# A change to a kernel

A Trainium2 kernel in Tile for eight cores. Each change is traced through the code before it is run; then its result is given, and at the end why.

## The inputs

From the reference program:

~~~python
kernel_name = 'mk_conv_preact_d1_conv_nchw256_d2cb5a'
_drawn_inputs = setup_float32
def setup_float32(seed: int = 0):
    np.random.seed(seed)
    _w = jnp.asarray
    def _rec_inputs():
        import jax
        import jax.numpy as jnp
        _gk = jax.random.key(0)
        x = -0.0003957 + 1 * jax.random.normal(jax.random.fold_in(_gk, 1), (16, 256, 56, 56), jnp.float32)
        return x
    x = _rec_inputs()
    def _L0_conv_setup():
        import jax, jax.numpy as jnp
        import numpy as np
        DIM, K, B, H, W = (256, 7, 16, 56, 56)
        EPS = 1e-05
        def _conv(x, w, pad, groups=1):
            return jax.lax.conv_general_dilated(x, w, window_strides=(1, 1), padding=[(pad, pad), (pad, pad)], dimension_numbers=('NCHW', 'OIHW', 'NCHW'), feature_group_count=groups)
        def _bn(x, g, b, m, v):
            scale = g / jnp.sqrt(v + EPS)
            bias = b - m * scale
            return x * scale[None, :, None, None] + bias[None, :, None, None]
        def _silu(x):
            return x * jax.nn.sigmoid(x)
        key = jax.random.key(0)
        ks = jax.random.split(key, 12)
        f = lambda k_, shp, s=0.05: jax.random.normal(k_, shp, jnp.float32) * s
        d = {'x': jax.random.normal(ks[0], (B, DIM, H, W), jnp.float32), 'w3': f(ks[1], (DIM, DIM, 3, 3)), 'g1': 1.0 + f(ks[2], (DIM,)), 'b1': f(ks[3], (DIM,)), 'm1': f(ks[4], (DIM,)), 'v1': jax.random.uniform(ks[4], (DIM,), jnp.float32) + 0.5, 'w1': f(ks[5], (DIM, DIM, 1, 1)), 'g2': 1.0 + f(ks[6], (DIM,)), 'b2': f(ks[7], (DIM,)), 'm2': f(ks[8], (DIM,)), 'v2': jax.random.uniform(ks[8], (DIM,), jnp.float32) + 0.5, 'dw7': f(ks[9], (DIM, 1, 7, 7)), 'dwk': f(ks[10], (DIM, 1, K, K)), 'g3': 1.0 + f(ks[11], (DIM,)), 'b3': f(ks[11], (DIM,)), 'm3': f(ks[11], (DIM,)), 'v3': jax.random.uniform(ks[11], (DIM,), jnp.float32) + 0.5}
        return d
    _L0_conv_all = _L0_conv_setup()
    _L0_conv_in = {k: v for k, v in _L0_conv_all.items() if k in ('w3', 'g1', 'b1', 'm1', 'v1', 'w1', 'g2', 'b2', 'm2', 'v2', 'dw7', 'dwk', 'g3', 'b3', 'm3', 'v3', )}
    del _L0_conv_all
    return {
        "x": x,
        "L0_conv_w3": _L0_conv_in["w3"],
        "L0_conv_g1": _L0_conv_in["g1"],
        "L0_conv_b1": _L0_conv_in["b1"],
        "L0_conv_m1": _L0_conv_in["m1"],
        "L0_conv_v1": _L0_conv_in["v1"],
        "L0_conv_w1": _L0_conv_in["w1"],
        "L0_conv_g2": _L0_conv_in["g2"],
        "L0_conv_b2": _L0_conv_in["b2"],
        "L0_conv_m2": _L0_conv_in["m2"],
        "L0_conv_v2": _L0_conv_in["v2"],
        "L0_conv_dw7": _L0_conv_in["dw7"],
        "L0_conv_dwk": _L0_conv_in["dwk"],
        "L0_conv_g3": _L0_conv_in["g3"],
        "L0_conv_b3": _L0_conv_in["b3"],
        "L0_conv_m3": _L0_conv_in["m3"],
        "L0_conv_v3": _L0_conv_in["v3"],
    }
def setup_float32(seed=0):
    import zlib
    import numpy as np
    out = dict(_drawn_inputs(seed))
    spreads = {}
    factors = {'L0_conv_b1': 3.752,
     'L0_conv_m1': 3.216,
     'L0_conv_g2': 3.666,
     'L0_conv_b2': 3.26,
     'L0_conv_m2': 3.269,
     'L0_conv_b3': 3.17,
     'L0_conv_m3': 3.018}
    for name, (base, spread) in spreads.items():
        noise = np.random.default_rng([zlib.crc32(name.encode()), seed]).standard_normal(out[name].shape)
        drawn = base * np.exp(spread * noise) if base else spread * noise
        out[name] = jnp.asarray(drawn.astype(out[name].dtype))
    for name, factor in factors.items():
        out[name] = (out[name] * factor).astype(out[name].dtype)
    return out
def setup_inputs():
    return {k: jnp.asarray(v).astype(jnp.bfloat16) for k, v in setup_float32(0).items()}
~~~

## The kernel

This version passes the check below.

~~~python
import concourse.tile as tile
from concourse import mybir, bass
from concourse.libnrt import PhysicalAddress
from concourse.masks import make_identity
from concourse.replica_groups import get_dma_mask_from_physical, logical_to_physical_core_id
BF = mybir.dt.bfloat16
F32 = mybir.dt.float32
HF = mybir.dt.float16
ET = mybir.EngineType
AF = mybir.ActivationFunctionType
ALU = mybir.AluOpType
HW = 3136
W = 56
PW = 62
NB = 7
BW = NB * W
CHUNKS = [[(0, 2), (2, 2), (4, 2), (6, 1)]] * 2 + [[(0, 1), (1, 2), (3, 2), (5, 2)], [(k, 1) for k in range(7)]]
WARM = 20
HALVES = [(0, 0), (0, 1), (1, 0), (2, 1), (2, 2)]
PAR = ["g1", "b1", "m1", "v1", "g2", "b2", "m2", "v2", "g3", "b3", "m3", "v3"]
GI = [[3, -2, -2, 1, 1, 0], [0, -2, 2, 2, -2, 0], [0, -2, -2, 4, 4, 12]]
def input_shard_spec():
    return {"x": (("core_a", "core_b", "hbm"), None, None, None)}
def arm_route(arm):
    rank = arm.logical % 8
    lead = (arm.logical - rank) % 128
    pd = logical_to_physical_core_id(lead, arm.node_id_4, trn_type="TRN2")
    mask = get_dma_mask_from_physical(arm.pa.phys, pd)
    while bin(mask).count("1") > 8:
        mask &= mask - 1
    return rank, PhysicalAddress.from_phys(pd), mask
def kernel(tc, ins, outs):
    nc = tc.nc
    out = outs[0]
    x = ins["x"]
    p_ = {k[len("L0_conv_"):]: v for k, v in ins.items() if k.startswith("L0_conv_")}
    outv = out.rearrange("n c h w -> n c (h w)")
    xv = x.rearrange("n (b p) h w -> p n b (h w)", p=128)
    units = [(i, b) for i in range(2) for b in range(2)]
    NC, NU = 4, 4
    parts = {(u, c): 2 if (u, c) in HALVES else 1 for u, cs in enumerate(CHUNKS) for c in range(len(cs))}
    width = {k: CHUNKS[k[0]][k[1]][1] * 8 * W // parts[k] for k in parts}
    gat = {(*k, h): nc.dram_tensor(f"gat{k[0]}{k[1]}{h}", [8, 128, width[k]], BF, kind="Internal")
           for k in parts for h in range(parts[k])}
    Z = nc.dram_tensor("ztab", [256, 147], BF, kind="Internal")
    with tc.sbuf_pool(name="const", bufs=1) as cp, \
            tc.sbuf_pool(name="stacks", bufs=2) as sp, \
            tc.sbuf_pool(name="small", bufs=4) as wp, \
            tc.sbuf_pool(name="evp", bufs=8) as ep, \
            tc.sbuf_pool(name="late1", bufs=1) as lp1, \
            tc.sbuf_pool(name="late", bufs=2) as lp, \
            tc.sbuf_pool(name="reps", bufs=2) as rp, \
            tc.psum_pool(name="psd", bufs=2) as psd, \
            tc.psum_pool(name="psw", bufs=2) as psw:
        xt = {u: cp.tile([128, HW], BF, name=f"xt{u[0]}{u[1]}") for u in units}
        xn = cp.tile([128, 14, NB, PW], BF, name="xn")
        Vb = [cp.tile([128, 6, 58, 14], HF, name=f"V{b}") for b in range(3)]
        V = {(0, 0): Vb[0], (0, 1): Vb[1], (1, 0): Vb[2], (1, 1): Vb[0]}
        wU = cp.tile([128, 2, 2, 3, 6, 128], HF, name="wU")
        wD = cp.tile([112, 32, 8, 56], BF, name="wD")
        dpl = [cp.tile([128, 6, 28, 14], HF, name=f"dpl{h}") for h in range(2)]
        d4 = cp.tile([128, 3, 392], HF, name="d4")
        tt = cp.tile([128, 6, 392], HF, name="tt")
        par = cp.tile([128, 12, 2], BF, name="par")
        Dn = cp.tile([128, 8, BW], BF, name="Dn")
        setup = tc.sbuf_pool(name="setup", bufs=1)
        su = setup.__enter__()
        idn = su.tile([128, 3, 6, 128], HF, name="idn")
        first = tc.sbuf_pool(name="first", bufs=1)
        su0 = first.__enter__()
        kn = su0.tile([128, 2, 2, 49], BF, name="kn")
        kz = su0.tile([128, 2, 147], BF, name="kz")
        ident = su0.tile([128, 128], BF, name="ident")
        w3r = [p.tile([128, 2304], BF, name=f"w3r{m}") for m, p in enumerate((su0, su))]
        w1r = [p.tile([128, 256], BF, name=f"w1r{m}") for m, p in enumerate((su0, su))]
        half = HW // 2
        def load_params(eng, qs, ns=range(3)):
            for n in ns:
                for q in qs:
                    eng.dma_start(out=par[:, 4 * n + q, :], in_=p_[PAR[4 * n + q]].rearrange("(b p) -> p b", p=128))
        order = tc.manual_schedule(engines={ET.SP, ET.PE, ET.DVE, ET.Activation, ET.Pool})
        order.__enter__()
        nc.scalar.dma_start(out=xt[0, 0][:, 0:half], in_=xv[:, 0, 0, 0:half])
        nc.scalar.dma_start(out=xt[0, 0][:, half:HW], in_=xv[:, 0, 0, half:HW])
        load_params(nc.sync, (3, 0), range(2))
        for n, k in enumerate(("dw7", "dwk")):
            nc.sync.dma_start(out=kn[:, n], in_=p_[k].rearrange("(b p) o kh kw -> p b (o kh kw)", p=128))
        nc.sync.dma_start(out=w3r[0][:], in_=p_["w3"][0:128].rearrange("o i kh kw -> o (i kh kw)"))
        nc.sync.dma_start(out=w1r[0][:], in_=p_["w1"][0:128].rearrange("o i kh kw -> o (i kh kw)"))
        make_identity(nc, ident[:])
        load_params(nc.gpsimd, (3, 0), [2])
        G = cp.tile([128, 128], F32, name="G")
        nc.gpsimd.memset(G[:], 0.125)
        g3d = G[:].rearrange("p (a c) -> p a c", c=8)
        nc.gpsimd.affine_select(out=g3d, in_=g3d, compare_op=ALU.is_ge, fill=0.0, base=0,
                                pattern=[[-8, 16], [0, 8]], channel_multiplier=1)
        nc.gpsimd.affine_select(out=g3d, in_=g3d, compare_op=ALU.is_ge, fill=0.0, base=7,
                                pattern=[[8, 16], [0, 8]], channel_multiplier=-1)
        mh = cp.tile([128, 8], F32, name="mh")
        nc.gpsimd.memset(mh[:], -0.5)
        nc.gpsimd.memset(xn[:, :, :, 0:3], 0.0)
        nc.gpsimd.memset(xn[:, :, :, 59:62], 0.0)
        nc.gpsimd.memset(xn[:, 0:3, 0, :], 0.0)
        nc.gpsimd.memset(xn[:, 11:14, 6, :], 0.0)
        nc.vector.memset(tt[:, 0:2], 0.0)
        nc.vector.memset(kz[:], 0.0)
        nc.vector.memset(wD[:, 0:16].bitcast(F32), 0.0)
        wz = tt[:, 0:2].rearrange("p k f -> p (k f)")
        wps = psd.tile([128, 3, 512], F32, name="psd")
        for _ in range(WARM):
            nc.tensor.matmul(wps[:, 0], lhsT=wz[:, 0:128], rhs=wz[:, 128:640], start=True, stop=True)
        warm = wp.tile([128, 1], F32, name="warm")
        nc.scalar.activation(out=warm[:], in_=ident[:, 0:1], func=AF.Silu)
        for kw_ in range(3):
            for v in range(6):
                nc.scalar.mul(out=idn[:, kw_, v, :], in_=ident[:], mul=float(GI[kw_][v]))
        def late_setup():
            for h in range(2):
                nc.gpsimd.memset(dpl[h][:, 0, :, 0:1], 0.0)
                nc.gpsimd.memset(dpl[h][:, 5, :, 13:14], 0.0)
            for b in range(2):
                v_edges(b)
        def v_edges(b):
            nc.gpsimd.memset(Vb[b][:, :, 0:1, :], 0.0)
            nc.gpsimd.memset(Vb[b][:, :, 57:58, :], 0.0)
        def later_setup():
            nc.gpsimd.memset(wD[:, 16:32].bitcast(F32), 0.0)
        def stats_a(i, b, between=None, lo=0, hi=7, st=None):
            if st is None:
                st = wp.tile([128, 7, 6], F32, name="st")
            for c in range(lo, hi):
                nc.vector.bn_stats(out=st[:, c, :], in_=xt[i, b][:, c * 448:(c + 1) * 448])
                if between:
                    between.get(c, lambda: None)()
            if hi < 7:
                return st
            mv = wp.tile([128, 2], F32, name="mv")
            nc.vector.bn_aggr(out=mv[:], in_=st[:])
            nc.vector.scalar_tensor_tensor(out=mv[:, 1:2], in0=mv[:, 0:1], scalar=mv[:, 0:1], in1=mv[:, 1:2],
                                           op0=ALU.mult, op1=ALU.add)
            return mv
        def stats_b(mv, fill=None, fill2=None, wide=False, pool=False):
            ps = (psd.tile([128, 3, 512], F32, name="psd")[:, 0] if wide else psw.tile([128, BW], F32, name="psw"))[:, 0:2]
            nc.tensor.matmul(ps, lhsT=G[:], rhs=mv[:], start=True, stop=True)
            if fill:
                fill()
            gm = wp.tile([128, 2], F32, name="gm")
            nc.vector.tensor_copy(out=gm[:], in_=ps)
            vg = wp.tile([128, 1], F32, name="vg")
            nc.vector.tensor_mul(out=vg[:], in0=gm[:, 0:1], in1=gm[:, 0:1])
            nc.vector.tensor_scalar(out=vg[:], in0=vg[:], scalar1=gm[:, 1:2], scalar2=-1.0, op0=ALU.subtract, op1=ALU.mult)
            nc.vector.tensor_scalar(out=vg[:], in0=vg[:], scalar1=0.0, scalar2=1e-5, op0=ALU.max, op1=ALU.add)
            rstd = wp.tile([128, 1], F32, name="rstd")
            nc.gpsimd.tensor_tensor(out=rstd[:], in0=vg[:], in1=mh[:, 0:1], op=ALU.pow)
            if fill2:
                fill2()
            nb = wp.tile([128, 1], F32, name="nb")
            eng = nc.gpsimd if pool else nc.vector
            eng.tensor_scalar(out=nb[:], in0=gm[:, 0:1], scalar1=rstd[:], scalar2=-1.0, op0=ALU.mult, op1=ALU.mult)
            return rstd[:], nb[:]
        def normalise(i, b, eng=nc.gpsimd):
            rstd, nb = nrm[i, b]
            x3 = xt[i, b][:].rearrange("p (k r w) -> p r k w", k=NB, r=8)
            for o_, i_ in ((xn[:, 3:11, :, 3:59], x3),
                           (xn[:, 0:3, 1:7, 3:59], x3[:, 5:8, 0:6, :]),
                           (xn[:, 11:14, 0:6, 3:59], x3[:, 0:3, 1:7, :])):
                eng.tensor_scalar(out=o_, in0=i_, scalar1=rstd, scalar2=nb, op0=ALU.mult, op1=ALU.add)
        def stack(i, b, half=None):
            if half != 1:
                stk[i, b] = sp.tile([112, 16, NB, PW], BF, name="stk")
            t = stk[i, b]
            for g in range(16) if half is None else range(8 * half, 8 * half + 8):
                nc.sync.dma_start(out=t[:, g].rearrange("p k w -> p (k w)"),
                                  in_=xn[8 * g:8 * g + 8].rearrange("p r k w -> p (r k w)"))
        def dw_table():
            nc.vector.tensor_add(out=kz[:, :, 49:98], in0=kn[:, 0], in1=kn[:, 1])
            nc.sync.dma_start(out=Z[:, :].rearrange("(b p) f -> p b f", p=128), in_=kz[:])
        def dw_weights(b):
            z = Z[:, :]
            for c in range(8):
                src = bass.AP(z.tensor, (128 * b + c) * 147, [[7, 14], [8 * 147, 16], [1, 56]])
                nc.sync.dma_start(out=wD[14 * c:14 * c + 14, 16 * b:16 * b + 16, c, :], in_=src)
        ve = cp.tile([128, 3, 2], F32, name="ve")
        rs = cp.tile([128, 3, 2], F32, name="rs")
        sc = cp.tile([128, 3, 2], F32, name="sc")
        bi = cp.tile([128, 3, 2], F32, name="bi")
        b12 = cp.tile([128, 2], F32, name="b12")
        p4 = par[:].rearrange("p (n q) b -> p n q b", q=4)
        def bn_a(lo, hi):
            nc.vector.tensor_scalar(out=ve[:, lo:hi], in0=p4[:, lo:hi, 3, :], scalar1=1e-5, scalar2=None, op0=ALU.add)
            nc.gpsimd.tensor_tensor(out=rs[:, lo:hi], in0=ve[:, lo:hi],
                                    in1=mh[:, 2 * lo:2 * hi].rearrange("p (a b) -> p a b", b=2), op=ALU.pow)
        def bn_s(lo, hi):
            nc.vector.tensor_mul(out=sc[:, lo:hi], in0=rs[:, lo:hi], in1=p4[:, lo:hi, 0, :])
        def bn_b():
            bn_s(2, 3)
            nc.vector.tensor_mul(out=bi[:], in0=sc[:], in1=p4[:, :, 2, :])
            nc.vector.tensor_sub(out=bi[:], in0=p4[:, :, 1, :], in1=bi[:])
            nc.vector.tensor_add(out=b12[:], in0=bi[:, 0, :], in1=bi[:, 1, :])
        t1 = [p.tile([128, 256], F32, name=f"t1{m}") for m, p in enumerate((su0, su))]
        def dense_scale(m):
            hv = w3r[m][:].bitcast(HF)
            if m == 0:
                for kb in range(2):
                    half_ = slice(1152 * kb, 1152 * kb + 1152)
                    nc.scalar.mul(out=hv[:, half_], in_=w3r[m][:, half_], mul=sc[:, 0, m:m + 1])
                nc.scalar.mul(out=t1[m][:], in_=w1r[m][:], mul=sc[:, 1, m:m + 1])
            else:
                nc.vector.tensor_scalar(out=hv, in0=w3r[m][:], scalar1=sc[:, 0, m:m + 1], scalar2=None, op0=ALU.mult)
                nc.vector.tensor_scalar(out=t1[m][:], in0=w1r[m][:], scalar1=sc[:, 1, m:m + 1], scalar2=None, op0=ALU.mult)
        def dense_join(m):
            c3 = w3r[m][:].bitcast(HF).rearrange("p (i t) -> p i t", t=9)[:, :, 4]
            nc.vector.tensor_add(out=c3, in0=c3, in1=t1[m][:])
        def dense_weights(m, n):
            kb, kh = divmod(n, 3)
            s3 = w3r[m][:].bitcast(HF).rearrange("p (i t) -> p i t", t=9)
            ps = psd.tile([128, 3, 512], F32, name="psd")
            for kw_ in range(3):
                lt = s3[:, kb * 128:(kb + 1) * 128, kh * 3 + kw_]
                for h in range(2):
                    lo = 1 if (h == 0 and kw_ > 0) else 0
                    hi = 2 if (h == 1 and kw_ == 1) else 3
                    nc.tensor.matmul(ps[:, h, lo * 128:hi * 128], lhsT=lt, rhs=idn[:, kw_, h * 3 + lo:h * 3 + hi, :],
                                     start=kw_ == 0, stop=kw_ == 2)
            nc.scalar.mul(out=wU[:, m, kb, kh, :, :].rearrange("p (h v) o -> p h (v o)", h=2), in_=ps[:, 0:2, 0:384], mul=1.0 / 12.0)
        def planes(i, b, h, slot, parts=range(3), pool=True):
            rstd, nb = nrm[i, b]
            d = dpl[slot]
            x4 = xt[i, b][:, h * half:(h + 1) * half].rearrange("p (h t q) -> p h t q", h=28, q=4)
            io = [(d[:, 1:5].rearrange("p k h t -> p k (h t)"), x4.rearrange("p h t q -> p q (h t)")),
                  (d[:, 0, :, 1:14], x4[:, :, 0:13, 3]),
                  (d[:, 5, :, 0:13], x4[:, :, 1:14, 0])]
            for k in parts:
                if pool:
                    nc.gpsimd.tensor_scalar(out=io[k][0], in0=io[k][1], scalar1=rstd, scalar2=nb, op0=ALU.mult, op1=ALU.add)
                else:
                    nc.scalar.activation(out=io[k][0], in_=io[k][1], func=AF.Identity, bias=nb, scale=rstd)
        def transform(i, b, h, slot, part=None):
            D = dpl[slot][:].rearrange("p k h t -> p k (h t)")
            o = V[i, b][:, :, 1 + 28 * h:29 + 28 * h, :].rearrange("p v h t -> p v (h t)")
            sub, add, ts = nc.vector.tensor_sub, nc.vector.tensor_add, nc.vector.tensor_scalar
            if part == 1:
                return transform_out(o)
            ts(out=d4[:], in0=D[:, 0:3], scalar1=4.0, scalar2=None, op0=ALU.mult)
            sub(out=tt[:, 0:2], in0=D[:, 3:5], in1=d4[:, 1:3])
            sub(out=tt[:, 2:4], in0=D[:, 3:5], in1=D[:, 1:3])
            sub(out=tt[:, 4], in0=d4[:, 0], in1=d4[:, 2])
            ts(out=tt[:, 2], in0=tt[:, 2], scalar1=2.0, scalar2=None, op0=ALU.mult)
            sub(out=tt[:, 5], in0=D[:, 5], in1=D[:, 3])
            if part is None:
                transform_out(o)
        def transform_out(o):
            sub, add = nc.vector.tensor_sub, nc.vector.tensor_add
            add(out=o[:, 1:4:2], in0=tt[:, 1:4:2], in1=tt[:, 0:3:2])
            sub(out=o[:, 2:5:2], in0=tt[:, 1:4:2], in1=tt[:, 0:3:2])
            add(out=o[:, 0], in0=tt[:, 4], in1=tt[:, 3])
            nc.vector.scalar_tensor_tensor(out=o[:, 5], in0=tt[:, 2], scalar=-2.0, in1=tt[:, 5], op0=ALU.mult, op1=ALU.add)
        def dw_step(b, stk, j):
            ps = psw.tile([128, BW], F32, name="psw")
            for d in range(7):
                for h in range(2):
                    g = 2 * j + h
                    lt = wD[:, 16 * b + g].rearrange("p c (o k) -> p k (c o)", k=7)[:, d]
                    nc.tensor.matmul(ps[64 * h:64 * h + 64, :], lhsT=lt, rhs=stk[:, g, :, d:d + W],
                                     start=d == 0, stop=d == 6, tile_position=(0, 64 * h))
            ev = ep.tile([128, BW], BF, name="ev")
            nc.scalar.copy(out=ev[:], in_=ps[:])
            return lambda: nc.sync.dma_start(out=Dn[16 * j:16 * j + 16].rearrange("p o f -> p (o f)"), in_=ev[:])
        nrm, stk = {}, {}
        ch = {}
        mv = stats_a(0, 0, {1: dw_table, 2: lambda: bn_a(0, 2), 4: lambda: bn_s(0, 2)})
        load_params(nc.gpsimd, (1, 2))
        nc.sync.dma_start(out=xt[0, 1][:], in_=xv[:, 0, 1, :])
        dw_weights(0)
        nc.sync.dma_start(out=w3r[1][:], in_=p_["w3"][128:256].rearrange("o i kh kw -> o (i kh kw)"))
        nc.sync.dma_start(out=w1r[1][:], in_=p_["w1"][128:256].rearrange("o i kh kw -> o (i kh kw)"))
        dense_scale(0)
        dense_weights(0, 0)
        nrm[0, 0] = stats_b(mv)
        bn_a(2, 3)
        normalise(0, 0, nc.vector)
        late_setup()
        stack(0, 0)
        for b in range(2):
            nc.sync.dma_start(out=xt[1, b][:], in_=xv[:, 1, b, :])
        dense_weights(0, 2)
        dense_weights(0, 3)
        dense_weights(0, 5)
        planes(0, 0, 0, 0, [0], False)
        dense_join(0)
        dense_weights(0, 1)
        dense_weights(0, 4)
        planes(0, 0, 0, 0, [1, 2], False)
        mv = stats_a(0, 1)
        mvs = {}
        def stats1(b, lo, hi):
            mvs[b] = stats_a(1, b, lo=lo, hi=hi, st=mvs.get(b))
        def stats2(b):
            nrm[1, b] = stats_b(mvs[b], pool=True)
        def dw_phase(u, slots):
            i, b = units[u]
            held = []
            for j in range(8):
                held.append(dw_step(b, stk[i, b], j))
                for f in slots.get(j, ()):
                    f()
                if u == 0 or u < NU - 1 and j >= 4:
                    for f in held:
                        f()
                    held.clear()
            return held
        def stats01():
            nrm[0, 1] = stats_b(mv, wide=True)
        def scale1():
            dense_scale(1)
            dense_join(1)
        dw_phase(0, {
            0: [stats01, lambda: transform(0, 0, 0, 0), lambda: planes(0, 1, 0, 1)],
            1: [lambda: transform(0, 1, 0, 1), lambda: normalise(0, 1)],
            2: [lambda: planes(0, 0, 1, 0, [0], False), lambda: planes(0, 1, 1, 1)],
            3: [lambda: planes(0, 0, 1, 0, [1, 2], False), scale1, lambda: transform(0, 0, 1, 0), later_setup],
            4: [lambda: transform(0, 1, 1, 1), bn_b],
        })
        first.__exit__(None, None, None)
        stack(0, 1)
        dw_weights(1)
        groups = [list(range(8))]
        def d_mm(u, c):
            i, b = units[u]
            b0, nb_ = CHUNKS[u][c]
            R, N = nb_ * 8, nb_ * 8 * 14
            ps = psd.tile([128, 3, 512], F32, name="psd")
            for kb, v in ((kb, v) for kb in range(2) for v in range(6)) if c == 0 else ((kb, v) for v in range(6) for kb in range(2)):
                for n in range(3 * kb, 3 * kb + 3):
                    kh = n % 3
                    nc.tensor.matmul(ps[:, v // 2, (v % 2) * N:(v % 2) * N + N], lhsT=wU[:, b, kb, kh, v, :],
                                     rhs=V[i, kb][:, v, b0 * 8 + kh:b0 * 8 + kh + R, :], start=n == 0 and (c > 0 or v % 2 == 0),
                                     stop=n == 5 and (c > 0 or v % 2 == 1))
            ch[u, c] = ps
        def d_ev(u, c):
            N = CHUNKS[u][c][1] * 8 * 14
            ps = ch[u, c]
            mt = lp1.tile([128, 6, 224], HF, name="m")
            m = mt[:].rearrange("p v f -> p (v f)")[:, 0:6 * N].rearrange("p (v f) -> p v f", v=6)
            nc.scalar.copy(out=m.rearrange("p (h v) f -> p h (v f)", v=2), in_=ps[:, :, 0:2 * N])
            ch[u, c] = m
        def d_a(u, c, between=None):
            N = CHUNKS[u][c][1] * 8 * 14
            m = ch[u, c]
            sd = lp1.tile([128, 4, 224], HF, name="sd")[:, :, 0:N]
            m13, m24 = m[:, 1:5:2, :], m[:, 2:5:2, :]
            nc.vector.tensor_add(out=sd[:, 0:2], in0=m13, in1=m24)
            nc.vector.tensor_sub(out=sd[:, 2:4], in0=m13, in1=m24)
            m05 = m[:, 0:6:5, :]
            hs = lp1.tile([128, 3, 224], HF, name="hs")[:, :, 0:N]
            nc.vector.tensor_scalar(out=hs[:, 0], in0=sd[:, 1], scalar1=0.5, scalar2=None, op0=ALU.mult)
            nc.vector.tensor_scalar(out=hs[:, 1], in0=sd[:, 3], scalar1=4.0, scalar2=None, op0=ALU.mult)
            nc.vector.tensor_scalar(out=hs[:, 2], in0=sd[:, 1], scalar1=2.0, scalar2=None, op0=ALU.mult)
            y4 = lp.tile([128, 4, 224], HF, name="y4")[:, :, 0:N]
            t2 = lp1.tile([128, 2, 224], HF, name="t2")[:, :, 0:N]
            nc.vector.tensor_add(out=t2, in0=m05, in1=sd[:, 0:3:2, :])
            if between:
                between()
            nc.vector.tensor_add(out=y4[:, 0:4:3, :], in0=t2, in1=hs[:, 0:2])
            nc.vector.tensor_add(out=y4[:, 1], in0=sd[:, 2], in1=sd[:, 3])
            nc.vector.tensor_add(out=y4[:, 2], in0=sd[:, 0], in1=hs[:, 2])
            ch[u, c] = y4
        def d_s1(u, c):
            b = units[u][1]
            b0, nb_ = CHUNKS[u][c]
            rep = rp.tile([128, 896], BF, name="rep")[:, 0:nb_ * 448]
            nc.scalar.activation(out=rep.rearrange("p (f q) -> p q f", q=4), in_=ch[u, c], func=AF.Silu,
                                 bias=b12[:, b:b + 1], scale=1.0)
            ch[u, c] = rep
        def d_s2(u, c):
            b = units[u][1]
            nc.scalar.activation(out=ch[u, c], in_=ch[u, c], func=AF.Silu, bias=bi[:, 2, b:b + 1], scale=sc[:, 2, b:b + 1])
        def d_x(u, c):
            xc = xt[units[u]][:, chunk_cols(u, c)]
            nc.vector.tensor_add(out=xc, in0=xc, in1=ch[u, c])
            for h in range(parts[u, c]):
                send(u, c, h)
                if (u, c, h) == (2, 2, 0):
                    open_exchange()
        def send_cols(u, c, h):
            lo = CHUNKS[u][c][0] * 448 + h * width[u, c]
            return slice(lo, lo + width[u, c])
        def chunk_cols(u, c):
            b0, nb_ = CHUNKS[u][c]
            return slice(b0 * 448, (b0 + nb_) * 448)
        rcv = {}
        flat = {"V2": Vb[2][:].rearrange("p v h t -> p (v h t)").bitcast(BF),
                "V2b": Vb[2][:].rearrange("p v h t -> p (v h t)").bitcast(BF)[:, 2240:], "V1": Vb[1][:].rearrange("p v h t -> p (v h t)").bitcast(BF), "x0": xt[0, 0][:], "x0c": xt[0, 0][:, 1792:HW],
                "x1": xt[0, 1][:], "x1b": xt[0, 1][:, 896:1792], "x1c": xt[0, 1][:, 1792:HW],
                "w0": wU[:, 0].rearrange("p a b c d -> p (a b c d)").bitcast(BF), "xn": xn[:].rearrange("p r k w -> p (r k w)"),
                "V1c": Vb[1][:].rearrange("p v h t -> p (v h t)").bitcast(BF)[:, HW:], "ttb": tt[:].rearrange("p k f -> p (k f)").bitcast(BF)[:, 896:], "d4": d4[:].rearrange("p k f -> p (k f)").bitcast(BF),
                "p0": dpl[0][:].rearrange("p k h t -> p (k h t)").bitcast(BF), "tt": tt[:].rearrange("p k f -> p (k f)").bitcast(BF),
                "p1": dpl[1][:].rearrange("p k h t -> p (k h t)").bitcast(BF)}
        pieces = {(0, 0, 0): [("V2", 5)], (0, 0, 1): [("V2b", 5)], (0, 1, 0): [("r0", 7)], (0, 1, 1): [("r0b", 7)], (0, 2, 0): [("r1", 7)],
                  (1, 0, 0): [("r0", 7)], (1, 0, 1): [("r0b", 7)],
                  (1, 1, 0): [("V1", 5)], (1, 2, 0): [("r1", 7)], (1, 3, 0): [("x0", 7)],
                  (2, 1, 0): [("p0", 5), ("d4", 2)], (2, 1, 1): [("p1", 5), ("tt", 2)],
                  (2, 2, 0): [("V1", 7)], (2, 2, 1): [("V1c", 3), ("ttb", 3)], (2, 3, 0): [("r0", 7)],
                  (3, 0, 0): [("w0", 7)], (3, 1, 0): [("r1", 7)], (3, 2, 0): [("r1b", 7)], (3, 3, 0): [("x1", 7)],
                  (3, 4, 0): [("xn", 7)], (3, 5, 0): [("x0", 7)], (3, 6, 0): [("p0", 5), ("p1", 2)]}
        def land(u, c, h):
            n, r, res = width[u, c], 1, []
            for key, m in pieces.get((u, c, h), ()):
                src = rcv[key] if key in rcv else flat[key]
                res.append((r, m, src[:, 0:m * n].rearrange("p (r f) -> p r f", f=n), True))
                r += m
            if r < 8:
                res.append((r, 8 - r, gat[u, c, h][r:8], False))
            return res
        exchanges = [[(0, 0)], [(0, 1), (0, 2), (0, 3)], [(1, 0)], [(1, 1), (1, 2), (1, 3), (2, 0)],
                     [(2, 1), (2, 2), (2, 3)], [(3, 0), (3, 1), (3, 2), (3, 3)], [(3, 4), (3, 5), (3, 6)]]
        exchanges = [[(*k, h) for k in e for h in range(parts[k])] for e in exchanges]
        blocks, ccs = [], []
        def landing(n):
            return [p[2] for k in exchanges[n] for p in land(*k)]
        def open_exchange():
            n = len(ccs)
            blocks.append(tc.collective(replica_groups=groups, shared_outs=landing(n), sems=len(exchanges[n]) + 1,
                                        alternate_barrier_sems=True, stream=f"s{n % 4}"))
            ccs.append(blocks[n].__enter__())
        unread = {}
        def send(u, c, h):
            src, dst = xt[units[u]][:, send_cols(u, c, h)], land(u, c, h)
            n = [(u, c, h) in e for e in exchanges].index(True)
            cc, chunks, final = ccs[n], exchanges[n], n == len(exchanges) - 1
            k, last = chunks.index((u, c, h)), chunks[-1] == (u, c, h)
            for at, arm in enumerate(tc.SwitchCoreId([ET.Pool], n=256)):
                rank, tpa, mask = arm_route(arm)
                if rank == 0:
                    if k == 0:
                        cc.wait_entry_barrier(synchronizes=landing(n))
                    cc.wait_inc(cc.sems[k], 7 * 8, acquire=[p[2] for p in dst])
                else:
                    r0, _, ap, sb = [p for p in dst if p[0] <= rank < p[0] + p[1]][0]
                    to = ap[:, rank - r0, :] if sb else ap[rank - r0]
                    cc.remote_dma(to, src, remote_sem=cc.sems[k], local_sem=cc.sems[-1],
                                  pid=tpa.pnc, routing_id=tpa.rid, dma_engine_mask=mask)
                    sent = unread.setdefault(at, {})
                    sent.setdefault(n, []).append((cc, bin(mask).count("1"), src))
                    for m in [m for m in sent if (last or u > 0) and (m < n or last and final)]:
                        held = sent.pop(m)
                        held[0][0].wait_inc(held[0][0].sems[-1], sum(h[1] for h in held),
                                            acquire_for_writing=[h[2] for h in held], block_collective=True)
            if k == 0:
                blocks[n].__exit__(None, None, None)
                if c == 0 and u == NU - 1:
                    open_exchange()
        def store(u, c):
            for h in range(parts[u, c]):
                store_part(u, c, h)
        def store_part(u, c, h):
            i, b = units[u]
            bsl, cs, dst = slice(b * 128, (b + 1) * 128), send_cols(u, c, h), land(u, c, h)
            ov = outv[2 + i:16:2, bsl, cs]
            for arm in tc.SwitchCoreId([ET.SP], n=256):
                if arm.logical % 8 == 0:
                    for r0, m, ap, sb in dst:
                        o = ov[r0 - 1:r0 - 1 + m]
                        nc.sync.dma_start(out=o.rearrange("n c f -> c n f") if sb else o, in_=ap)
        def own(u, lo=0, hi=HW):
            i, b = units[u]
            for arm in tc.SwitchCoreId([ET.SP], n=256):
                if arm.logical % 8 == 0:
                    nc.sync.dma_start(out=outv[i, b * 128:(b + 1) * 128, lo:hi], in_=xt[i, b][:, lo:hi])
        def d_t(u, c):
            b0, nb_ = CHUNKS[u][c]
            dv = Dn[:].rearrange("p o (k w) -> p o k w", w=W)[:, ::-1, b0:b0 + nb_, :].rearrange("p o k w -> p k o w")
            r4 = ch[u, c].rearrange("p (k o w) -> p k o w", k=nb_, o=8)
            nc.vector.tensor_add(out=r4, in0=r4, in1=dv)
        def dense_phase(u, fill={}, early=None):
            for c in range(NC):
                if not (early and c == NC - 1):
                    d_mm(u, c)
                d_ev(u, c)
                if early and c == NC - 2:
                    d_mm(u, c + 1)
                    open_exchange()
                    early()
                if c < NC - 1:
                    mid(u, c)
                for f in fill.get(c, ()):
                    f()
        def mid(u, c):
            if u == 2 and c == 0:
                d_a(u, c)
                d_s1(u, c)
                d_t(u, c)
                d_s2(u, c)
                d_x(u, c)
                return
            more = c > (1 if u == 2 else 0)
            if more:
                d_t(u, c - 1)
                d_s2(u, c - 1)
            d_a(u, c, (lambda: d_x(u, c - 1)) if more else None)
            if c < NC - 2:
                d_s1(u, c)
        def tail(u):
            def t0():
                d_s1(u, 2)
                d_t(u, 2)
                d_a(u, 3)
            def t2():
                d_s2(u, 2)
                d_x(u, 2)
            def t3():
                d_s1(u, 3)
                d_t(u, 3)
            def t4():
                d_s2(u, 3)
                d_x(u, 3)
            return [t0, t2, t3, t4]
        def st(u, c):
            return lambda: store(u, c)
        landp = tc.sbuf_pool(name="landp", bufs=1, reuse_waits="tile")
        d_mm(0, 0)
        d_ev(0, 0)
        open_exchange()
        d_a(0, 0)
        for n in range(5):
            dense_weights(1, n)
        d_s1(0, 0)
        stats1(0, 0, 2)
        d_t(0, 0)
        dense_weights(1, 5)
        d_s2(0, 0)
        stats1(0, 2, 4)
        d_x(0, 0)
        stats1(0, 4, 7)
        setup.__exit__(None, None, None)
        rcvp = landp.__enter__()
        rcv.update({f"r{k}": rcvp.tile([128, 7 * 896], BF, name=f"rcv{k}")[:] for k in range(2)})
        rcv.update({f"r{k}b": rcv[f"r{k}"][:, HW:] for k in range(2)})
        d_mm(0, 1)
        open_exchange()
        d_ev(0, 1)
        d_a(0, 1)
        d_s1(0, 1)
        d_mm(0, 2)
        stats2(0)
        planes(1, 0, 0, 0)
        normalise(1, 0)
        d_ev(0, 2)
        mid(0, 2)
        d_mm(0, 3)
        d_ev(0, 3)
        t = tail(0)
        store(0, 0)
        own(0, 0, 1792)
        store(0, 1)
        dw_phase(1, {
            0: [t[0]],
            1: [t[1], lambda: stack(1, 0, 0), st(0, 2), lambda: transform(1, 0, 0, 0, 0), lambda: planes(1, 0, 1, 1)],
            3: [t[2]],
            4: [t[3], lambda: stats1(1, 0, 7)],
            6: [lambda: v_edges(2)],
            7: [lambda: transform(1, 0, 0, 0, 1), lambda: transform(1, 0, 1, 1, 0)],
        })
        own(0, 1792, HW)
        store(0, 3)
        stack(1, 0, 1)
        open_exchange()
        dense_phase(1, {0: [lambda: stats2(1), lambda: planes(1, 1, 0, 0), lambda: planes(1, 1, 1, 1)],
                        1: [lambda: transform(1, 0, 1, 1, 1), st(1, 0)]}, lambda: normalise(1, 1))
        t = tail(1)
        store(1, 1)
        dw_phase(2, {
            0: [t[0]],
            1: [t[1], lambda: transform(1, 1, 0, 0, 0)],
            3: [t[2], lambda: own(1, 0, 1344), lambda: transform(1, 1, 0, 0, 1)],
            5: [t[3], lambda: transform(1, 1, 1, 1)],
        })
        open_exchange()
        store(1, 2)
        stack(1, 1, 0)
        own(1, 1344, HW)
        store(1, 3)
        stack(1, 1, 1)
        dense_phase(2)
        t = tail(2)
        store(2, 0)
        held = dw_phase(3, {0: [t[0]], 1: [t[1]], 3: [t[2], st(2, 1)], 4: [t[3]]})
        store(2, 2)
        for f in held:
            f()
        own(2)
        store(2, 3)
        last = len(CHUNKS[3]) - 1
        for c in range(last + 3):
            if c <= last:
                d_mm(3, c)
                d_ev(3, c)
            if 1 <= c <= last + 1:
                d_s1(3, c - 1)
            if 2 <= c:
                d_s2(3, c - 2)
            if c <= last:
                d_a(3, c, (lambda: d_t(3, c - 1)) if c else None)
            elif c == last + 1:
                d_t(3, last)
            if 2 <= c:
                d_x(3, c - 2)
        for c in range(last):
            store(3, c)
        own(3, 0, HW - 448)
        store(3, last)
        own(3, HW - 448, HW)
        landp.__exit__(None, None, None)
        order.__exit__(None, None, None)
~~~

## The check

Each version is built for the chip and then run in the instruction-level simulator with its race detector on. The run must end, and the outputs must be finite and agree with the reference within bounds. A version can fail by a data race, a semaphore race, a deadlock, NaN or inf, wrong values, a read of memory that it has not written, or a refusal by the build. The simulator fills memory that was never written with NaN and refuses most reads of bytes that still belong to an earlier tile. Tile gives a tile its slot at its first write; tiles of one tag take their slots in the order in which the code first writes them, while other ready work may be reordered; a deadlock over slots is found when the kernel is built.

## Change 1, to the kernel above

~~~diff
--- before.py
+++ after.py
@@ -400,7 +400,7 @@
                   (1, 0, 0): [("r0", 7)], (1, 0, 1): [("r0b", 7)],
                   (1, 1, 0): [("V1", 5)], (1, 2, 0): [("r1", 7)], (1, 3, 0): [("x0", 7)],
                   (2, 1, 0): [("p0", 5), ("d4", 2)], (2, 1, 1): [("p1", 5), ("tt", 2)],
-                  (2, 2, 0): [("V1", 7)], (2, 2, 1): [("V1c", 3), ("ttb", 3)], (2, 3, 0): [("r0", 7)],
+                  (2, 2, 0): [("V1", 7)], (2, 2, 1): [("V1c", 3), ("ttb", 3)], (2, 0, 0): [("r1", 7)], (2, 3, 0): [("r0", 7)],
                   (3, 0, 0): [("w0", 7)], (3, 1, 0): [("r1", 7)], (3, 2, 0): [("r1b", 7)], (3, 3, 0): [("x1", 7)],
                   (3, 4, 0): [("xn", 7)], (3, 5, 0): [("x0", 7)], (3, 6, 0): [("p0", 5), ("p1", 2)]}
         def land(u, c, h):
@@ -412,8 +412,8 @@
             if r < 8:
                 res.append((r, 8 - r, gat[u, c, h][r:8], False))
             return res
-        exchanges = [[(0, 0)], [(0, 1), (0, 2), (0, 3)], [(1, 0)], [(1, 1), (1, 2), (1, 3), (2, 0)],
-                     [(2, 1), (2, 2), (2, 3)], [(3, 0), (3, 1), (3, 2), (3, 3)], [(3, 4), (3, 5), (3, 6)]]
+        exchanges = [[(0, 0)], [(0, 1), (0, 2), (0, 3)], [(1, 0)], [(1, 1), (1, 2), (1, 3)],
+                     [(2, 0), (2, 1), (2, 2), (2, 3)], [(3, 0), (3, 1), (3, 2), (3, 3)], [(3, 4), (3, 5), (3, 6)]]
         exchanges = [[(*k, h) for k in e for h in range(parts[k])] for e in exchanges]
         blocks, ccs = [], []
         def landing(n):
@@ -575,8 +575,8 @@
             3: [t[2], lambda: own(1, 0, 1344), lambda: transform(1, 1, 0, 0, 1)],
             5: [t[3], lambda: transform(1, 1, 1, 1)],
         })
+        store(1, 2)
         open_exchange()
-        store(1, 2)
         stack(1, 1, 0)
         own(1, 1344, HW)
         store(1, 3)
~~~

### Trace

1. The hunks.
 - `pieces` gains `(2, 0, 0): [("r1", 7)]`, so that chunk leaves DRAM `gat[2,0,0]` for SBUF tile `rcv1`.
 - `exchanges` moves `(2, 0)` from list 3 to the head of list 4, which alters `sems`, `k`, `last` and `landing(n)`.
 - `store(1, 2)` moves ahead of the `open_exchange()` after `dw_phase(2)`.

2. Shape. `CHUNKS[2][0]` is (0,1) and (2,0) is not in `HALVES`, so the width is 1*8*56 = 448. `land` takes `src[:, 0:3136]` of `r1`, which has 6272 columns. r goes from 1 to 8, so no `gat` row remains. Ranks 1 to 7 find the piece, index 0 to 6, and write [128, 448] from an xt slice of the same shape. `store_part` takes the `sb` form with `n c f -> c n f`. SBUF is not grown.

3. Does each exchange still get opened before its first send? The opens, in order, are:
 - n=0 after `d_ev(0,0)`
 - n=1 after `d_mm(0,1)`
 - n=2 after `dw_phase(1)`
 - n=3 inside `dense_phase(1)` at c=2
 - n=4 after `dw_phase(2)`
 - n=5 at the send of (2,2,0)
 - n=6 at the send of (3,0,0)

 Chunk (2,0) is sent by `mid(2,0)` in `dense_phase(2)`, after open 4, so `ccs[4]` exists. Its k is 0, so the entry wait and `__exit__` now happen there, and (2,1,0) becomes k=1 without a second exit.

4. Semaphores. Exchange 3 has 3 parts, so 4 semaphores. Exchange 4 has (2,0,0), (2,1,0), (2,1,1), (2,2,0), (2,2,1), (2,3,0), so 7, with indices 0 to 5 for arrivals and -1 for local. Each arrival index belongs to one chunk. Root waits 56: seven senders with masks cut to 8 engines, as for every other chunk. The sum over all exchanges is unchanged. How many one collective may take is not printed.

5. Is a local wait lost by removing (2,0,0) from list 3? The pop rule is `(last or u > 0) and (m < n or last and final)`. Exchange 2's sends pop at (1,1,0), n=3. Exchange 3's three sends pop at (2,0,0), n=4, where m=3 < 4; (1,3,0), its last member, was sent in slot 5 of `dw_phase(2)`, so the sum covers all three. Exchange 4 pops at (3,0,0), now with six entries, (2,0,0) included. None is dropped.

6. Who last uses `r1` before (2,0,0) lands? (1,2,0) fills all 6272 columns, sent in slot 1 of `dw_phase(2)`, and `store(1, 2)` reads them on root. A remote write over that read would race. The read now precedes `open_exchange()`, and `landing(4)` puts the `r1` view in `shared_outs`, so root's readiness is declared over a region whose reader is already traced. The Trainium skill says a DMA's data is settled only by its completion semaphore, so queue position would not suffice; the dependence on the shared region supplies that wait. With the old order this read would have come after the open.

7. Who uses `r1` next? Exchange 5 places (3,1,0) in its first 3136 columns and (3,2,0) in `r1b`. Open 5 sits in `d_x(2,2)`, run by `t[1]` of `tail(2)` in slot 1 of `dw_phase(3)`. `store(2, 0)` is written before `dw_phase(3)`. `mid(2,2)` sends only (2,1), so open 5 cannot come sooner. The new reader therefore precedes the declaration. Columns of `r1b` were last read by `store(1, 2)`.

8. Could the earlier entry wait form a cycle? Pool at (2,0,0) needs root ready: `r1` read by `store(1,2)`, `V1` by `store(1,1)`, `r0` by `st(1,0)`, and `p0`, `p1`, `tt`, `d4` last used by `transform(1,1,1,1)`. Each is placed before open 4. `store(1,2)` needs the arrival wait of (1,2,0), earlier on Pool. The SP work after it, `stack(1,1,0)`, depends on `normalise(1,1)`, done in `dense_phase(1)`. Nothing needed waits on (2,0,0).

9. Alternating barriers: exchange 4's barrier is now met at (2,0,0), earlier than (2,1,0), and still before open 6. Exchange 2's was met at (1,0,0), before open 4. No sharing pair gets closer.

10. Forecast: no fault found. The riskiest access is the remote write of (2,0,0) into `r1` against root's `store(1, 2)`; the moved line ahead of `open_exchange()`, with `shared_outs=landing(n)`, closes it. The residue is the collective's unseen semaphore allotment.

Verdict before the run: it passes the check (chance of passing: 85 in 100).

### Result

The version passed the check.

## Why change 1 passed

A near version failed with a data race:

~~~text
concourse.bass_interp.WorkerRaceCondition: Worker process crashed during simulation: 1 (exit code 1)
Worker 1 raised bass_rust.RaceCondition: Multi-core race on rcv1_1286: prior op issued by core 0, current op issued by core 3 (detected on core 0)
WRITE(rcv1_1286) without proper synchronization with prior op READ(rcv1_1286) that updates DMAHW7_88 to 240, but this WRITE only waited on DMAHW7_88 >= 208. The prior op is SDMA packets on HWDGE queue of SP (qSPDynamicHW) engines 0,1,2,3,4,5,6,7,8,9,10,11,12,13,14,15 (#117 on engine 0).
[cut]
~~~

From that version to this one:

~~~diff
--- before.py
+++ after.py
@@ -401,5 +401,5 @@
                   (1, 1, 0): [("V1", 5)], (1, 2, 0): [("r1", 7)], (1, 3, 0): [("x0", 7)],
                   (2, 1, 0): [("p0", 5), ("d4", 2)], (2, 1, 1): [("p1", 5), ("tt", 2)],
-                  (2, 2, 0): [("V1", 7)], (2, 2, 1): [("V1c", 3), ("ttb", 3), ("r1b", 1)], (2, 0, 0): [("r1", 7)], (2, 3, 0): [("r0", 7)],
+                  (2, 2, 0): [("V1", 7)], (2, 2, 1): [("V1c", 3), ("ttb", 3)], (2, 0, 0): [("r1", 7)], (2, 3, 0): [("r0", 7)],
                   (3, 0, 0): [("w0", 7)], (3, 1, 0): [("r1", 7)], (3, 2, 0): [("r1b", 7)], (3, 3, 0): [("x1", 7)],
                   (3, 4, 0): [("xn", 7)], (3, 5, 0): [("x0", 7)], (3, 6, 0): [("p0", 5), ("p1", 2)]}
@@ -576,6 +576,6 @@
             5: [t[3], lambda: transform(1, 1, 1, 1)],
         })
+        store(1, 2)
         open_exchange()
-        store(1, 2)
         stack(1, 1, 0)
         own(1, 1344, HW)
~~~

The weak point is the peers' push of (2,0,0) into `r1` while the root's `store(1, 2)` may still be reading that tile: (1,2,0) landed there at 7 × 896 = 6272 columns, and the new chunk rewrites the first 7 × 448 = 3136. The line that keeps it right is `store(1, 2)`, placed before the `open_exchange()` that names `r1` in `shared_outs=landing(n)`, so the readiness given to peers covers that read.

The near version had the store after that open. Its message reports a write from core 3 to `rcv1` on core 0 that waited for `DMAHW7_88 >= 208`, while an SP-queue read raises it to 240. The pair is not named, but the read is numbered #117 on the SP queue. Counted through the code, the root issues 117 SP DMAs before `store(1, 2)`, so numbered from zero that read is `store(1, 2)`. Of the chunks in exchange 4, only (2,0,0) and the extra `("r1b", 1)` of (2,2,1) land in `rcv1`. The extra piece takes only rank 7, and rank 3's (2,2,1) slice goes to `V1c`; with core 3 as rank 3, the write is (2,0,0).

That piece would also have had `store(2, 2)` read `r1b` after the open whose landing holds (3,2,0); this is a second hazard, not run alone, and it is gone here. The rule, that the open covers only reads traced before it, comes from the code together with the message.

On a chip. No chip run of this version is shown, and a pass in the simulator leaves that open.

The trace in hindsight. Step 6 decided it, naming the write, the reader and the moved line. Its claim that `shared_outs` "supplies that wait" rested on unprinted builder behaviour; the near version's failure beside this pass supports it.

False in step 8: `p0` "last used by `transform(1,1,1,1)`"; that call uses slot 1, and `dpl[0]` is last read by `transform(1, 1, 0, 0, 0)`, still before the open. Also "arrival wait of (1,2,0), earlier on Pool": that `wait_inc` itself executes nothing and makes the later store wait for the count.

The pass settles the semaphore-allotment doubt in steps 4 and 10.

To carry over. When a chunk's landing place is moved into a receive tile that an earlier chunk used, check that every local read of the old contents is written before the open of the collective whose `shared_outs` names the tile; that open does not cover a read written after it.
